# A change to a kernel

A Trainium2 kernel in Tile. Each change is traced through the code before it is run; then its result is given, and at the end why.

## The inputs

From the reference program:

~~~python
kernel_name = 'mk_adj_resnorm_d2_adj_128_c4e846'
def setup_inputs(seed: int = 0):
    np.random.seed(seed)
    _w = jnp.asarray
    def _rec_inputs():
        import jax
        import jax.numpy as jnp
        _gk = jax.random.key(seed)
        x = -0.0003929 + 0.9999 * jax.random.normal(jax.random.fold_in(_gk, 1), (16, 1024, 128), jnp.float32)
        _a = jax.random.bernoulli(jax.random.fold_in(_gk, 2), 0.015625, (1024, 1024))
        _a = jnp.logical_or(_a, jnp.swapaxes(_a, -1, -2))
        _a = jnp.logical_or(_a, jnp.eye(1024, dtype=bool))
        _af = _a.astype(jnp.float32)
        _af = _af * jax.random.uniform(jax.random.fold_in(_gk, 3), (1024, 1024), jnp.float32, 0.05, 0.00012207)
        adj = _af
        return x, adj
    x, adj = _rec_inputs()
    def _L0_gnn_setup():
        import jax, jax.numpy as jnp
        import numpy as np
        key = jax.random.key(seed)
        k1, k2, k3, k4 = jax.random.split(key, 4)
        B, N, F_in, F_out = (16, 8192, 128, 128)
        x = jax.random.normal(k1, (B, N, F_in), dtype=jnp.float32)
        adj = jax.random.uniform(k2, (N, N), dtype=jnp.float32) / N
        stdv = 1.0 / np.sqrt(F_in)
        weight = jax.random.uniform(k3, (F_in, F_out), dtype=jnp.float32, minval=-stdv, maxval=stdv)
        bias = jax.random.uniform(k4, (F_out,), dtype=jnp.float32, minval=-stdv, maxval=stdv)
        return {'x': x, 'adj': adj, 'weight': weight, 'bias': bias}
    _L0_gnn_all = _L0_gnn_setup()
    _L0_gnn_in = {k: v for k, v in _L0_gnn_all.items() if k in ('weight', 'bias', )}
    del _L0_gnn_all
    def _L1_gnn_setup():
        import jax, jax.numpy as jnp
        import numpy as np
        B, N, D = (32, 1024, 128)
        TIME_STEP = 5
        key = jax.random.key(seed)
        ks = jax.random.split(key, 12)
        s2 = 1.0 / np.sqrt(2 * D)
        s1 = 1.0 / np.sqrt(D)
        return {'input': jax.random.normal(ks[0], (B, N, D), jnp.float32), 'in_matrix': jax.random.uniform(ks[1], (N, N), jnp.float32), 'out_matrix': jax.random.uniform(ks[2], (N, N), jnp.float32), 'w3_w': jax.random.normal(ks[3], (D, 2 * D), jnp.float32) * s2, 'w3_b': jnp.zeros((D,), jnp.float32), 'u3_w': jax.random.normal(ks[4], (D, D), jnp.float32) * s1, 'u3_b': jnp.zeros((D,), jnp.float32), 'w4_w': jax.random.normal(ks[5], (D, 2 * D), jnp.float32) * s2, 'w4_b': jnp.zeros((D,), jnp.float32), 'w5_w': jax.random.normal(ks[6], (D, 2 * D), jnp.float32) * s2, 'w5_b': jnp.zeros((D,), jnp.float32), 'u5_w': jax.random.normal(ks[7], (D, D), jnp.float32) * s1, 'u5_b': jnp.zeros((D,), jnp.float32), 'time_step': TIME_STEP}
    _L1_gnn_all = _L1_gnn_setup()
    _L1_gnn_in = {k: v for k, v in _L1_gnn_all.items() if k in ('w3_w', 'w3_b', 'u3_w', 'u3_b', 'w4_w', 'w4_b', 'w5_w', 'w5_b', 'u5_w', 'u5_b', )}
    del _L1_gnn_all
    return {
        "x": x,
        "adj": adj,
        "L0_gnn_weight": _L0_gnn_in["weight"],
        "L0_gnn_bias": _L0_gnn_in["bias"],
        "L1_gnn_w3_w": _L1_gnn_in["w3_w"],
        "L1_gnn_w3_b": _L1_gnn_in["w3_b"],
        "L1_gnn_u3_w": _L1_gnn_in["u3_w"],
        "L1_gnn_u3_b": _L1_gnn_in["u3_b"],
        "L1_gnn_w4_w": _L1_gnn_in["w4_w"],
        "L1_gnn_w4_b": _L1_gnn_in["w4_b"],
        "L1_gnn_w5_w": _L1_gnn_in["w5_w"],
        "L1_gnn_w5_b": _L1_gnn_in["w5_b"],
        "L1_gnn_u5_w": _L1_gnn_in["u5_w"],
        "L1_gnn_u5_b": _L1_gnn_in["u5_b"],
    }
~~~

## The kernel

This version passes the check below. Parts that the changes do not touch are left out, as marked.

~~~python
from collections import deque
from contextlib import ExitStack, nullcontext
import concourse.bass as bass
import concourse.tile as tile
from concourse import mybir
from concourse.bass import ts
from concourse.masks import make_identity
from concourse._compat import with_exitstack
F32 = mybir.dt.float32
AF = mybir.ActivationFunctionType
ALU = mybir.AluOpType
EPS = 1e-5
STEPS = 5
QUAD = 4
@with_exitstack
def kernel_body(
    ctx: ExitStack,
    tc: tile.TileContext,
    x: bass.AP,
    adj: bass.AP,
    w0: bass.AP,
    b0: bass.AP,
# ... lines 23 to 33 left out
):
    nc = tc.nc
    B, N, D = x.shape
    P = 128
    C = N // P
    HALF = N // 2
    QT = N // 4
    SQ = 32
    CH = C // 2
    assert D == P and N == 1024 and B % QUAD == 0
    NQ = B // QUAD
    PSUM = bass.MemoryType.PSUM
    const = ctx.enter_context(tc.tile_pool(name="const", bufs=1))
    work = ctx.enter_context(tc.tile_pool(name="work", bufs=1))
    dram = ctx.enter_context(tc.tile_pool(name="dram", bufs=1, space=bass.MemoryType.DRAM))
    ps_m = ctx.enter_context(tc.tile_pool(name="ps_m", bufs=1, space=PSUM))
    rows = const.tile([P, QUAD, N], F32, name="rows")
    hid = const.tile([P, QUAD, N], F32, name="hid")
    agg = const.tile([P, QUAD, N], F32, name="agg")
    tsum = const.tile([P, 4, 2, HALF], F32, name="tsum")
    first = const.tile([P, 2, N], F32, name="first")
    hvs = const.tile([P, 2, HALF], F32, name="hvs")
    inner = [const.tile([P, 4, 2, QT], F32, name=f"inner{i}") for i in range(2)]
    ypad = [const.tile([P, N], F32, name=f"ypad{i}") for i in range(2)]
    z_of = [tsum[:, i].rearrange("p k x -> p (k x)") for i in (1, 0)]
    rh_of = [tsum[:, i].rearrange("p k x -> p (k x)") for i in (2, 3)]
    saved = dram.tile([B, P, N], F32, name="saved")
    turned = [dram.tile([16, P, 64], F32, name=f"turned{i}") for i in range(3)]
    closing = [dram.tile([16, P, 64], F32, name=f"closing{i}") for i in range(QUAD)]
    hidden = [dram.tile([16, P, 64], F32, name=f"hidden{i}") for i in range(QUAD)]
    seeded = [ps_m.tile([P, HALF], F32, name=f"seeded{i}") for i in range(2)]
    pb = ps_m.tile([P, HALF], F32, name="pb")
    turns = [0]
    def bank(name, i=None):
        if i is None:
            i = turns[0]
            turns[0] = (i + 1) % 3
        return ps_m.tile([P, HALF], F32, tag=f"g{i}", name=name)
    def as_rows(b, src):
        return src[b].rearrange("(p c) d -> p c d", c=C)
    def chunked(t):
        return t.rearrange("p (c d) -> p c d", c=C)
    def chunk_cols(t, c):
        return t.rearrange("p (n q c) -> p n c q", n=4, c=2)[:, c // 2, c % 2]
    def load(q, dst, src_of, ks=range(QUAD)):
        for k in ks:
            nc.sync.dma_start(dst[:, k], src_of(q * QUAD + k))
    def x_rows(b):
        return x[b].rearrange("(p c) d -> p (c d)", c=C)
    def saved_rows(b):
        return saved[b]
    queues = (nc.sync, nc.scalar)
# ... lines 86 to 94 left out
    power = const.tile([P, C], F32, name="power")
    nc.vector.memset(power, -0.5)
    warm = const.tile([P, 1], F32, name="warm")
    nc.scalar.copy(warm, power[:, :1])
    ident = const.tile([P, P], F32, name="ident")
    make_identity(nc, ident)
    blk = [const.tile([P, 2, CH, HALF], F32, name=f"a{i}") for i in range(2)]
    s1 = const.tile([P, CH, HALF], F32, name="s1")
    s2 = const.tile([P, CH, HALF], F32, name="s2")
    s4 = const.tile([P, CH, HALF], F32, name="s4")
    outer = {
        1: blk[0][:, 0], 2: blk[0][:, 1], 3: s4, 4: blk[1][:, 1], 5: s1, 6: s2, 7: blk[1][:, 0],
    }
    e12 = const.tile([P, 2, 4, 2, QT], F32, name="e12")
    extra = {n: const.tile([P, 3, 2, QT], F32, name=f"e{n}") for n in range(3, 8)}
    extra.update({1: e12[:, 0], 2: e12[:, 1]})
    def quarter(n, i, j):
        return outer[n][:, 2 * j : 2 * j + 2, ts(i, QT)]
    left = {}
    for n in outer:
        e = extra[n]
        left[n] = {
            1: quarter(n, 0, 0), 2: quarter(n, 0, 1), 3: e[:, 2], 4: quarter(n, 1, 1),
            5: e[:, 0], 6: e[:, 1], 7: e[:, 3] if n < 3 else quarter(n, 1, 0),
        }
    def left_sums(a11, a12, a21, a22, s1, s2, s3, s4, put=lambda op: op):
        put(nc.vector.tensor_add(s1, a21, a22))
        put(nc.vector.tensor_sub(s2, s1, a11))
        put(nc.vector.tensor_sub(s4, a12, s2))
        return put(nc.vector.tensor_sub(s3, a11, a21))
    def inner_left(n, *put):
        lt = left[n]
        left_sums(lt[1], lt[2], quarter(n, 1, 0), lt[4], lt[5], lt[6], lt[7], lt[3], *put)
    def inner_left_12():
        a = [[blk[0][:, :, 2 * j : 2 * j + 2, ts(i, QT)] for j in range(2)] for i in range(2)]
        return left_sums(*a[0], *a[1], e12[:, :, 0], e12[:, :, 1], e12[:, :, 3], e12[:, :, 2])
    def turn_adj(c):
        cols = raws[c].rearrange("p (q k) -> p k q", k=C)
        i, at = divmod(c, CH)
        for j in range(2):
            pt = bank(f"pt_adj_{c}_{j}")
            pt3 = pt.rearrange("p (k q) -> p k q", k=CH)
            for k in range(CH):
                op = nc.tensor.transpose(pt3[:, k, :], cols[:, j * CH + k, :], ident)
                if c < CH:
                    tc.keep_in_program_order(op)
            dst = blk[i][:, j, :, ts(at, P)]
            if j == 0 and i == 0:
                nc.vector.tensor_copy(dst, pt3)
            else:
                nc.scalar.copy(dst, pt3)
    for t in (pb, *seeded):
        for k in range(CH):
            nc.tensor.matmul(t[:, ts(k, P)], ident, ident, start=(k == 0), stop=True,
                             skip_group_check=True)
    for c in range(CH):
        turn_adj(c)
    last_left = inner_left_12()
    w0_sb = const.tile([P, D], F32, name="w0_sb")
    b0_bc = const.tile([P, D], F32, name="b0_bc")
    bias = const.tile([P, 8], F32, name="bias")
    bz = const.tile([P, 1], F32, name="bz")
    br = const.tile([P, 1], F32, name="br")
    bh = const.tile([P, 1], F32, name="bh")
    w_t = {n: const.tile([P, D], F32, name=f"{n}_t") for n in ("w3", "w4", "w5", "u3", "u5")}
    def layer0_weights():
        nc.sync.dma_start(w0_sb, w0)
        nc.sync.dma_start(b0_bc, bass.AP(tensor=b0.tensor, offset=b0.offset, ap=[[0, P], [1, D]]))
    raw_of = {
        "w3": (w3_w, hvs[:, 0, : 2 * D]), "w4": (w4_w, hvs[:, 0, 2 * D :]),
        "w5": (w5_w, hvs[:, 1, : 2 * D]), "u3": (u3_w, hvs[:, 1, 2 * D : 3 * D]),
        "u5": (u5_w, hvs[:, 1, 3 * D :]),
    }
    def load_layer1_weights():
        for j, v in enumerate((w3_b, w4_b, w5_b, u3_b, u5_b)):
            nc.sync.dma_start(bias[:, j : j + 1], v[:, None])
        for w, raw in raw_of.values():
            nc.sync.dma_start(raw, w)
    def layer1_weights():
        tc.keep_in_program_order(nc.vector.tensor_add(bz, bias[:, 0:1], bias[:, 3:4]))
        tc.keep_in_program_order(nc.vector.tensor_add(br, bias[:, 1:2], bias[:, 3:4]))
        tc.keep_in_program_order(nc.vector.tensor_add(bh, bias[:, 2:3], bias[:, 4:5]))
        for w, raw in raw_of.values():
            if w.shape[1] == 2 * D:
                tc.keep_in_program_order(
                    nc.vector.tensor_add(raw[:, :D], raw[:, :D], raw[:, D : 2 * D])
                )
    def turn_weights():
        for name, (_, raw) in raw_of.items():
            pt = bank(f"pt_{name}")
            tc.keep_in_program_order(nc.tensor.transpose(pt[:, :P], raw[:, :D], ident))
            nc.vector.tensor_copy(w_t[name], pt[:, :P])
    def layernorm(y, tag, store, now=False):
        n = y.shape[1]
        stats = work.tile([P, C, 6], F32, tag="stats", bufs=2, name=f"stats_{tag}")
        mv = work.tile([P, C, 2], F32, tag="mv", bufs=3, name=f"mv_{tag}")[:, :n]
        for c in range(n + 1):
            if c < n:
                pin(nc.vector.bn_stats(stats[:, c, :], y[:, c, :]))
            if c > 0:
                last_stats[0] = pin(nc.vector.bn_aggr(mv[:, c - 1, :], stats[:, c - 1, :]))
        rstd = work.tile([P, C], F32, tag="rstd", bufs=6, name=f"rstd_{tag}")[:, :n]
        shift = work.tile([P, C], F32, tag="shift", bufs=6, name=f"shift_{tag}")[:, :n]
        if now in (True, "DVE"):
            pin(nc.vector.tensor_scalar(rstd, mv[:, :, 1], EPS, None, ALU.add))
            pin(nc.vector.tensor_scalar(shift, mv[:, :, 0], -1.0, None, ALU.mult))
            nc.gpsimd.tensor_tensor(rstd, rstd, power[:, :n], ALU.pow)
            if now != "DVE":
                nc.gpsimd.tensor_tensor(shift, shift, rstd, ALU.mult)
        else:
            nc.gpsimd.tensor_scalar(rstd, mv[:, :, 1], EPS, None, ALU.add)
            nc.gpsimd.tensor_tensor(rstd, rstd, power[:, :n], ALU.pow)
            nc.gpsimd.tensor_tensor(shift, mv[:, :, 0], rstd, ALU.mult)
            nc.gpsimd.tensor_scalar(shift, shift, -1.0, None, ALU.mult)
        def apply(c):
            return nc.scalar.activation(
                y[:, c, :], y[:, c, :], AF.Identity,
                bias=shift[:, c : c + 1], scale=rstd[:, c : c + 1],
            )
        def put():
            nc.sync.dma_start(store, y)
        if now == "DVE":
            def step():
                for c in range(n):
                    pin(nc.vector.tensor_scalar(
                        y[:, c, :], y[:, c, :], shift[:, c : c + 1], rstd[:, c : c + 1],
                        ALU.add, ALU.mult,
                    ))
                put()
            return step
        elif now is True:
            for c in range(n):
                pin(apply(c))
            pin(nc.scalar.dma_start(store, y))
        else:
            for c in range(n):
                waiting.append((slot[0], lambda c=c: tc.keep_in_program_order(apply(c))))
            waiting.append((slot[0], put))
    last_stats, closed = [None], [None]
    waiting = deque()
    slot = [0]
    def drain(n, age=14, time=0):
        slot[0] += time
        while waiting and n > 0 and slot[0] - waiting[0][0] >= age:
            waiting.popleft()[1]()
            n -= 1
    def inner_sums(xs, dst):
        yield nc.vector.tensor_sub(dst[0], xs(0, 1), xs(0, 0))
        yield nc.vector.tensor_sub(dst[1], xs(1, 1), dst[0])
        yield nc.vector.tensor_sub(dst[2], xs(1, 1), xs(0, 1))
        yield nc.vector.tensor_sub(dst[3], xs(1, 0), dst[1])
    def blocks_of(src, ns):
        if ns in ((1, 2), (3,)):
            v = src.rearrange("p b (h j x) -> p b h j x", h=2, j=2)
            if ns == (1, 2):
                return lambda j, k: v[:, k, :, j]
            return lambda j, k: v[:, 2 + k, 1:2, j]
        at = {(6, 7): slice(1, 3), (5, 4): slice(0, 4, 3)}[ns]
        return lambda j, k: tsum[:, at, k, ts(j, QT)]
    def sums_of(src, ns, pinned=False):
        t = inner[0 if ns in ((1, 2), (6, 7)) else 1]
        for op in inner_sums(blocks_of(src, ns), [t[:, i, : len(ns)] for i in range(4)]):
            if pinned:
                tc.keep_in_program_order(op)
        return op
    def first_sums(src):
        return inner_sums(blocks_of(src, (1, 2)), [inner[0][:, i] for i in range(4)])
    def outer_sums(src, early=True, late=True, pinned=False):
        lo, hi = src[:, 0:2], src[:, 2:4]
        put = tc.keep_in_program_order if pinned else lambda op: op
        if early:
            put(nc.vector.tensor_sub(tsum[:, 2], hi[:, :, HALF:], hi[:, :, :HALF]))
            op = put(nc.vector.tensor_add(tsum[:, 1], tsum[:, 2], lo[:, :, :HALF]))
        if late:
            nc.vector.tensor_sub(tsum[:, 0], hi[:, :, :HALF], lo[:, :, :HALF])
            op = nc.vector.tensor_sub(tsum[:, 3], lo[:, :, HALF:], tsum[:, 1])
        return op
    def behind_closing():
        return tc.issue_after(closed[0].ins) if closed[0] else nullcontext()
    def chain(tag, src, turned, ns, results, hooks, order=(1, 5, 6, 2, 7, 3, 4)):
        xs = blocks_of(src, ns)
        t = inner[0 if ns in ((1, 2), (6, 7)) else 1]
        w = len(ns) * QT
        right = {
            1: xs(0, 0), 2: xs(1, 0), 3: xs(1, 1), 4: t[:, 3], 5: t[:, 0], 6: t[:, 1], 7: t[:, 2],
        }
# ... lines 281 to 285 left out
        pa = ps_m.tile([P, HALF], F32, tag="a", name=f"pa_{tag}")
        pc = ps_m.tile([P, HALF], F32, tag="c", name=f"pc_{tag}")
        fa, fb, fc = flat(pa), flat(pb), flat(pc)
        x11, x12, x21, x22 = results(0, 0), results(0, 1), results(1, 0), results(1, 1)
        after = {
            1: lambda: nc.scalar.copy(fb, fa),
            5: lambda: nc.scalar.copy(x22, fc),
            6: lambda: nc.scalar.copy(x12, fb),
            2: lambda: nc.scalar.copy(x11, fa),
            7: lambda: nc.vector.tensor_add(x22, fb, x22),
# ... lines 296 to 299 left out
        for item in order:
# ... lines 301 to 303 left out
            for o in part:
                n = ns[o]
                for c in range(2):
# ... lines 307 to 311 left out
                    if turned and a in (5, 6, 2) and ns in ((1, 2), (3,)) and o == c == 0:
                        tc.keep_in_program_order(product)
                    if item != a or (ns == (5, 4) and a == 4):
                        tc.keep_in_program_order(product)
            if o < len(ns) - 1:
                continue
            with tc.high_priority(), behind_closing():
                after[a]()
            drain(2 if len(ns) == 2 else 1, time=len(ns))
        for hook in hooks.get("end", ()):
            hook()
    def aggregate(tag, src, hooks, turned=True):
        c12 = agg[:, 2:4, :HALF]
        def two(t):
            return t.rearrange("p (k n) -> p k n", k=2)
        def into(t):
            v = t.rearrange("p o (k i n) -> p o k i n", k=2, i=2)
            return lambda i, k: v[:, :, k, i]
        chain(f"12_{tag}", src, turned, (1, 2), into(first), hooks.get(12, {}))
        if turned:
            sums_of(src, (3,), True)
            outer = outer_sums(src, True, False, True)
        inner_67 = sums_of(src, (6, 7), turned)
        with tc.issue_after(inner_67.ins) if turned else nullcontext():
            if turned:
                outer_sums(src, False)
            nc.vector.tensor_add(agg[:, 0:2, :HALF], two(first[:, 0]), two(first[:, 1]))
        with tc.issue_after(outer.ins) if turned else nullcontext():
            chain(
                f"3_{tag}", src, turned, (3,), lambda i, k: agg[:, 2 + k : 3 + k, ts(i, QT)],
                hooks.get(3, {}),
            )
        sums_of(src, (5, 4))
        p6, p7, p5, p4 = (src[:, k] for k in range(4))
        chain(f"67_{tag}", src, turned, (6, 7), into(src[:, 0:2]), hooks.get(67, {}))
        nc.vector.tensor_add(p6, p6, first[:, 0])
        nc.vector.tensor_add(p7, p7, p6)
        nc.vector.tensor_add(c12, c12, two(p6))
        chain(
            f"54_{tag}", src, turned, (5, 4), into(src[:, 2:4]), hooks.get(54, {}),
            order=(1, 5, 6, 2, 7, (3, (0,)), 4, (3, (1,))),
        )
        for dst, a, b in ((0, p7, p4), (1, p7, p4), (2, p7, p5), (3, p7, p5)):
            cols = ts(dst % 2, HALF)
            nc.vector.tensor_add(agg[:, dst, HALF:], a[:, cols], b[:, cols])
            if dst >= 2:
                nc.vector.tensor_add(agg[:, dst, :HALF], agg[:, dst, :HALF], p5[:, cols])
    def seed_bias():
        for po in seeded:
            with tc.high_priority():
                tc.keep_in_program_order(nc.scalar.copy(
                    po.rearrange("p (k d) -> p k d", k=CH),
                    b0_bc[:, None, :].broadcast_to([P, CH, D]),
                ))
    def project(q, k, y):
        b = q * QUAD + k
        y = chunked(y)
        for h in range(2):
# ... lines 370 to 381 left out
    in_order = tc.keep_in_program_order
    UNITS = [(k, h if k < 3 else 1 - h) for k in range(QUAD) for h in range(2)]
    part_of = [0, 1, 2]
    next_sums = [None]
    pus = {}
    def gate_first(tag, u, part=None, seed=True):
        k, h = UNITS[u]
        pu = bank(f"pu_{tag}_{k}_{h}", part if part is None else part_of[part])
        in_order(nc.tensor.matmul(
            pu, w_t["u3"], hid[:, k, ts(h, HALF)], start=True, stop=True, skip_group_check=True
        ))
        pus[u] = pu
        if seed:
            gate_seed(u)
    def gate_seed(u):
        pin(nc.scalar.copy(seeded[u % 2], pus[u]))
    def gates_begin(tag, n):
        for u in range(n):
            gate_first(tag, u, u, u < 2)
    def gate_r(u, rest=True):
        k, h = UNITS[u]
        rh, cols, pu = rh_of[k % 2], ts(h, HALF), pus.pop(u)
        in_order(nc.tensor.matmul(
            pu, w_t["w4"], agg[:, k, cols], start=False, stop=True, skip_group_check=True
        ))
        pin(nc.scalar.activation(rh[:, cols], pu, AF.Sigmoid, bias=br))
        if rest:
            gate_rh(u)
    def gate_rh(u):
        k, h = UNITS[u]
        rh, cols = rh_of[k % 2], ts(h, HALF)
        pin(nc.vector.tensor_mul(rh[:, cols], rh[:, cols], hid[:, k, cols]))
    def gate_z(u):
        k, h = UNITS[u]
        cols, pz = ts(h, HALF), seeded[u % 2]
        in_order(nc.tensor.matmul(
            pz, w_t["w3"], agg[:, k, cols], start=False, stop=True, skip_group_check=True
        ))
        pin(nc.scalar.activation(z_of[k % 2][:, cols], pz, AF.Sigmoid, bias=bz))
    def update_products(tag, k, h, part=None):
        cols = ts(h, HALF)
        ph = bank(f"ph_{tag}_{k}_{h}", part if part is None else part_of[part])
        in_order(nc.tensor.matmul(ph, w_t["w5"], agg[:, k, cols], start=True, stop=False))
# ... lines 425 to 427 left out
        return ph
    def update_half(tag, k, h, part=None, urgent=False):
        cols = ts(h, HALF)
        ph = update_products(tag, k, h, part)
        hv = rh_of[k % 2][:, cols]
        pin(nc.scalar.activation(hv, ph, AF.Tanh, bias=bh))
        pinned = in_order if urgent else pin
        if urgent and h == 1:
            next_sums[0] = first_sums(rows)
            pinned(next(next_sums[0]))
        pinned(nc.vector.tensor_sub(hv, hv, hid[:, k, cols]))
        pinned(nc.vector.tensor_mul(hv, hv, z_of[k % 2][:, cols]))
        pinned(nc.vector.tensor_add(hid[:, k, cols], hid[:, k, cols], hv))
        if urgent:
            pinned(turn_rows(k, h))
            for _ in range(2 - h):
                pinned(next(next_sums[0]))
            if h == 1:
                fetch_rows(2)
    def half_of(h):
        return (slice(None), 4) if h is None else (ts(h, HALF), 2)
    def between(k, h):
        return turned[k % 2] if h is None else turned[2][ts(h, 8)]
    def turn_rows(k, h=None, to=None):
        cols, n = half_of(h)
        to = between(k, h) if to is None else to
        t = ypad[k % 2][:, cols]
        op = nc.vector.transpose(
            t.rearrange("p (to n j c) -> p n to c j", to=4, n=n, c=2),
            hid[:, k, cols].rearrange("p (n to i c) -> p n to c i", to=4, n=n, c=2),
        )
        tc.keep_in_program_order(nc.sync.dma_start(
            to.rearrange("g p x -> p g x"), t.rearrange("p (g x) -> p g x", x=64)
        ))
        return op
    def fetch_rows(k, h=None, come=None, dst=None):
        cols, n = half_of(h)
        come = between(k, h) if come is None else come
        dst = rows[:, k] if dst is None else dst
        src = come.rearrange("(to n) (s j) x -> to j (n s) x", n=n, s=4)
        for to in range(4):
            tc.keep_in_program_order(nc.sync.dma_start(
                dst[ts(to, SQ), cols].rearrange("j (m x) -> j m x", x=64), src[to]
            ))
    def turn_hidden(k, y, stage):
        v = y.rearrange("p (n c a j) -> p a n c j", n=4, c=2, a=4)
        w = 4 // len(stage)
        for f, t in enumerate(stage):
            if w == 4:
                nc.vector.transpose(t.rearrange("p (a n i c) -> p a n c i", a=4, n=4, c=2), v)
            else:
                for a in range(w):
                    nc.vector.transpose(
                        t[:, ts(a, QT)].rearrange("p (n i c) -> p n c i", n=4, c=2),
                        v[:, w * f + a],
                    )
            nc.sync.dma_start(
                hidden[k][ts(f, 4 * w)].rearrange("g p x -> p g x"),
                t.rearrange("p (g x) -> p g x", x=64),
            )
    def fetch_hidden(k):
        src = hidden[k].rearrange("(a n) (b j) x -> a j (n b) x", a=4, b=4)
        for a in range(4):
            nc.sync.dma_start(
                hid[ts(a, SQ), k].rearrange("j (m x) -> j m x", x=64), src[a]
            )
    def to_hidden(k):
        turn_hidden(k, rows[:, k], [agg[:, 2 * (k % 2) + f, HALF:] for f in range(2)])
        fetch_hidden(k)
    def turn(name, k, h):
        pt = bank(name)
        pt3 = pt.rearrange("p (k q) -> p k q", k=CH)
        for c in range(CH):
            pin(nc.tensor.transpose(pt3[:, c, :], chunk_cols(hid[:, k], h * CH + c), ident))
        return pt3
    def finish_half(q, k, h, y):
        cols = ts(h, CH)
        pt = turn(f"pt1_{q * QUAD + k}_{h}", k, h)
        with tc.high_priority():
            pin(nc.vector.tensor_add(y[:, cols, :], pt, y[:, cols, :]))
    def finish(q, k, y):
        for h in range(2):
            finish_half(q, k, h, chunked(y))
    def normalize(q, k, y, now=False):
        b = q * QUAD + k
        layernorm(chunked(y), f"1_{b}", as_rows(b, out), now)
    def normalize_part(q, k, cols, y, now):
# ... lines 515 to 517 left out
        )
    def call(f, *args):
        return lambda: f(*args)
    def projections(q):
# ... lines 522 to 525 left out
        hooks = {a: [call(project, q, k, ys[k])] for k, a in enumerate((5, 2, 3, "end"))}
# ... lines 527 to 529 left out
        for at in (ts(0, CH // 2), ts(1, CH // 2)):
# ... lines 531 to 540 left out
        put = tc.keep_in_program_order
# ... lines 542 to 548 left out
    def turn_rest():
        for c in range(CH, C):
            turn_adj(c)
            if c % 2:
                outer_s1(c // 2 - 2)
    def outer_s1(at):
        cols = ts(at, QT)
        nc.vector.tensor_add(s1[:, :, cols], outer[7][:, :, cols], outer[4][:, :, cols])
    def outer_left():
        put = tc.keep_in_program_order
# ... lines 559 to 561 left out
    for q in range(NQ):
        room = rooms[q % 2]
        hooks = {}
        if q == 0:
# ... lines 566 to 569 left out
            }
            hooks[67] = {1: [call(inner_left, 5), call(inner_left, 4)]}
            layer0_weights()
            with tc.issue_after(last_left.ins):
                sums_of(rows, (1, 2))
        else:
            hooks[12] = projections(q - 1)
            hooks[12][6] += [call(sums_of, room, (3,)), call(outer_sums, room, False, True)]
        def fetch(q=q):
            drain(99, 0)
            if q == 0:
                for dst, b in [(hid[:, k], QUAD + k) for k in range(QUAD)] + [
                    (ypad[k], k) for k in range(2)
                ]:
                    tc.keep_in_program_order(nc.gpsimd.dma_start(dst, x_rows(b)))
                load_layer1_weights()
                return
            for k in range(2):
                nc.sync.dma_start(ypad[k], x_rows(q * QUAD + k))
            if q + 1 < NQ:
                load(q + 1, rooms[(q + 1) % 2], x_rows)
            else:
                load(0, rows, saved_rows)
        def ahead(room):
            sums_of(room, (1, 2))
            outer_sums(room, True, False)
        hooks.setdefault(67, {})["end"] = [fetch]
        hooks[54] = {7: [call(ahead, rooms[(q + 1) % 2])]}
        if q == 1:
            hooks[54][5] = [layer1_weights]
            hooks[54][4] = [turn_weights]
        if q == 0:
            with tc.issue_after(last_left.ins):
                aggregate(f"x{q}", room, hooks, False)
        else:
# ... lines 605 to 620 left out
    def ending(q, tag):
        strict[0] = True
        for k in range(QUAD):
            if k > 0:
                for f in (gate_first, None):
                    for u in (2 * k, 2 * k + 1):
                        if f:
                            f(tag, u)
                        else:
                            gate_r(u)
                            gate_z(u)
                if k < QUAD - 1:
                    drain(99, 0)
                finish(q, k - 1, rows[:, k - 1])
                if k < QUAD - 1:
                    normalize(q, k - 1, rows[:, k - 1])
            if k < QUAD - 1:
                for h in range(2):
                    update_half(tag, k, h)
        z, rh = z_of[k % 2], rh_of[k % 2]
        y = rows[:, k]
        rest = [t.rearrange("p a b c -> p (a b c)")[:, :HALF] for t in inner]
        for h in (1, 0):
            cols = ts(h, HALF)
            nc.gpsimd.tensor_mul(rest[h], z[:, cols], hid[:, k, cols])
            nc.gpsimd.tensor_sub(rest[h], hid[:, k, cols], rest[h])
        pieces = {1: [slice(HALF, N)], 0: [slice(0, QT), slice(QT, HALF)]}
        ph = {h: update_products(tag, k, h) for h in (1, 0)}
        for h in (1, 0):
            drain(5 if h else 4, 0)
            normalize_part(q, k - 1, ts(1 - h, CH), rows[:, k - 1], False)
            for cols in pieces[h]:
                at = slice(cols.start % HALF, (cols.stop - 1) % HALF + 1)
                pin(nc.scalar.activation(rh[:, cols], ph[h][:, at], AF.Tanh, bias=bh))
                pin(nc.vector.tensor_mul(rh[:, cols], rh[:, cols], z[:, cols]))
        drain(99, 0)
        steps = []
        for cols in (slice(CH, C), slice(0, 2), slice(2, CH)):
            h, n = cols.start // CH, cols.stop - cols.start
            pt3 = bank(f"pt_end_{cols.start}").rearrange("p (c d) -> p c d", c=CH)[:, :n]
            for part, src in enumerate((rest[h], rh[:, ts(h, HALF)])):
                v = src.rearrange("p (n q c) -> p n c q", n=2, c=2)
                for c in range(n):
                    at = cols.start % CH + c
                    pin(nc.tensor.matmul(
                        pt3[:, c, :], v[:, at // 2, at % 2], ident,
                        start=(part == 0 and c == 0), stop=(part == 1), skip_group_check=True,
                    ))
            pin(nc.vector.tensor_add(chunked(y)[:, cols], pt3, chunked(y)[:, cols]))
            steps.append(normalize_part(q, k, cols, y, True if h else "DVE"))
        for step in steps[1:]:
            step()
    for q in range(NQ):
        for s in range(STEPS):
# ... lines 675 to 690 left out
            else:
                hooks = {54: {}}
            last = s == STEPS - 1
            end = last and q == NQ - 1
            k = s if q else s - 1
            if q < NQ - 1 and 0 <= k < QUAD:
                hooks[3] = {1: [call(next_load, q + 1, k)]}
                hooks[67] = {1: [call(next_turn, k)]}
            if q > 0 and s > 0:
                hooks.setdefault(67, {})[5] = [call(close_load, q - 1, s - 1)]
                hooks[54] = {6: [call(close, q - 1, s - 1)]}
            if q == s == 0:
                hooks[54][3, (0,)] = [call(gates_begin, tag, 3)]
            hooks[54][4] = [call(gate_r, 0, False)]
            hooks[54][3, (1,)] = [call(gate_z, 0)]
            aggregate(tag, rows, hooks, s > 0)
            if end:
                load(q, rows, saved_rows)
            elif last:
                load(q + 1, rows, saved_rows)
            with behind_closing():
                gate_rh(0)
            if not end:
                gate_seed(2)
            gate_r(1)
            gate_z(1)
            if end:
                turns[0] = part_of[2]
                ending(q, tag)
                break
            def updated(k):
                if last:
                    turn_rows(k, None, closing[k])
                    fetch_hidden(k)
                elif k < 3:
                    turn_rows(k)
                    if k < 2:
                        fetch_rows(k)
            def step_update(u, part):
                k, h = UNITS[u]
                if last and u == 4:
                    sums_of(rows, (1, 2))
                    sums_of(rows, (3,))
                update_half(tag, k, h, part, not last and k == 3)
                if u % 2:
                    updated(k)
            for u in range(3, 8):
                gate_first(tag, u, (u - 3) % 3)
                step_update(u - 3, (u - 2) % 3)
                gate_r(u - 1)
                gate_z(u - 1)
            step_update(5, 2)
            gate_r(7)
            gate_z(7)
            step_update(6, 0)
            step_update(7, 1)
            part_of.insert(0, part_of.pop())
            then = f"{q}_{s + 1}" if not last else f"{q + 1}_0"
            gates_begin(then, 2 if q == NQ - 1 and s == STEPS - 2 else 3)
            if not last:
                fetch_rows(3, 1)
                fetch_rows(3, 0)
_INS = [
    "x", "adj", "L0_gnn_weight", "L0_gnn_bias",
    "L1_gnn_w3_w", "L1_gnn_w3_b", "L1_gnn_u3_w", "L1_gnn_u3_b", "L1_gnn_w4_w", "L1_gnn_w4_b",
    "L1_gnn_w5_w", "L1_gnn_w5_b", "L1_gnn_u5_w", "L1_gnn_u5_b",
]
_OUTS = [((16, 1024, 128), "float32")]
def kernel(**inputs):
# ... lines 760 to 766 left out
    for name in _INS:
        a = _np.ascontiguousarray(inputs[name])
        arrays[f"in_{name}_dram"] = a
        args.append(nc.dram_tensor(f"in_{name}_dram", a.shape, _mybir.dt.from_np(a.dtype), kind="ExternalInput").ap())
    for i, (shape, dtype) in enumerate(_OUTS):
        dt = _mybir.dt.from_np(_np.dtype(dtype))
        args.append(nc.dram_tensor(f"out_{i}_dram", shape, dt, kind="ExternalOutput").ap())
# ... lines 774 to 779 left out
~~~

## The check

Each version is built for the chip and then run in the instruction-level simulator with its race detector on. The run must end, and the outputs must be finite and agree with the reference within bounds. A version can fail by a data race, a semaphore race, a deadlock, NaN or inf, wrong values, a read of memory that it has not written, or a refusal by the build. The simulator fills memory that was never written with NaN and refuses most reads of bytes that still belong to an earlier tile. Tile gives a tile its slot at its first write; tiles of one tag take their slots in the order in which the code first writes them, while other ready work may be reordered; a deadlock over slots is found when the kernel is built.

## Change 1, to the kernel above

~~~diff
--- before.py
+++ after.py
@@ -58,7 +58,7 @@
     z_of = [tsum[:, i].rearrange("p k x -> p (k x)") for i in (1, 0)]
     rh_of = [tsum[:, i].rearrange("p k x -> p (k x)") for i in (2, 3)]
     saved = dram.tile([B, P, N], F32, name="saved")
-    turned = [dram.tile([16, P, 64], F32, name=f"turned{i}") for i in range(3)]
+    turned = [dram.tile([16, P, 64], F32, name=f"turned{i}") for i in range(QUAD)]
     closing = [dram.tile([16, P, 64], F32, name=f"closing{i}") for i in range(QUAD)]
     hidden = [dram.tile([16, P, 64], F32, name=f"hidden{i}") for i in range(QUAD)]
     seeded = [ps_m.tile([P, HALF], F32, name=f"seeded{i}") for i in range(2)]
@@ -105,7 +105,8 @@
     outer = {
         1: blk[0][:, 0], 2: blk[0][:, 1], 3: s4, 4: blk[1][:, 1], 5: s1, 6: s2, 7: blk[1][:, 0],
     }
-    e12 = const.tile([P, 2, 4, 2, QT], F32, name="e12")
+    e12 = const.tile([P, 2, 3, 2, QT], F32, name="e12")
+    start3 = hvs.rearrange("p n (o q) -> p n o q", o=2)
     extra = {n: const.tile([P, 3, 2, QT], F32, name=f"e{n}") for n in range(3, 8)}
     extra.update({1: e12[:, 0], 2: e12[:, 1]})
     def quarter(n, i, j):
@@ -115,7 +116,7 @@
         e = extra[n]
         left[n] = {
             1: quarter(n, 0, 0), 2: quarter(n, 0, 1), 3: e[:, 2], 4: quarter(n, 1, 1),
-            5: e[:, 0], 6: e[:, 1], 7: e[:, 3] if n < 3 else quarter(n, 1, 0),
+            5: e[:, 0], 6: e[:, 1], 7: start3[:, n - 1] if n < 3 else quarter(n, 1, 0),
         }
     def left_sums(a11, a12, a21, a22, s1, s2, s3, s4, put=lambda op: op):
         put(nc.vector.tensor_add(s1, a21, a22))
@@ -127,7 +128,11 @@
         left_sums(lt[1], lt[2], quarter(n, 1, 0), lt[4], lt[5], lt[6], lt[7], lt[3], *put)
     def inner_left_12():
         a = [[blk[0][:, :, 2 * j : 2 * j + 2, ts(i, QT)] for j in range(2)] for i in range(2)]
-        return left_sums(*a[0], *a[1], e12[:, :, 0], e12[:, :, 1], e12[:, :, 3], e12[:, :, 2])
+        return left_sums(*a[0], *a[1], e12[:, :, 0], e12[:, :, 1], start3, e12[:, :, 2])
+    def settle_left_12():
+        for n in (1, 2):
+            nc.scalar.copy(quarter(n, 1, 0), left[n][7])
+            left[n][7] = quarter(n, 1, 0)
     def turn_adj(c):
         cols = raws[c].rearrange("p (q k) -> p k q", k=C)
         i, at = divmod(c, CH)
@@ -156,7 +161,10 @@
     bz = const.tile([P, 1], F32, name="bz")
     br = const.tile([P, 1], F32, name="br")
     bh = const.tile([P, 1], F32, name="bh")
-    w_t = {n: const.tile([P, D], F32, name=f"{n}_t") for n in ("w3", "w4", "w5", "u3", "u5")}
+    w_t = {n: const.tile([P, D], F32, name=f"{n}_t") for n in ("u3", "u5")}
+    split = const.tile([P, 10, D], F32, name="split")
+    SPLIT = {"w4": 0, "w3": 2, "w5": 4}
+    gate_left = {a: split[:, i] for a, i in {1: 0, 2: 1, 3: 9, 4: 3, 5: 6, 6: 7, 7: 8}.items()}
     def layer0_weights():
         nc.sync.dma_start(w0_sb, w0)
         nc.sync.dma_start(b0_bc, bass.AP(tensor=b0.tensor, offset=b0.offset, ap=[[0, P], [1, D]]))
@@ -179,11 +187,33 @@
                 tc.keep_in_program_order(
                     nc.vector.tensor_add(raw[:, :D], raw[:, :D], raw[:, D : 2 * D])
                 )
+                low, high = raw[:, None, :64], raw[:, None, 64:D]
+                tc.keep_in_program_order(nc.vector.tensor_copy(
+                    raw[:, D : 2 * D].rearrange("p (e x) -> p e x", e=2),
+                    high.broadcast_to([P, 2, 64]),
+                ))
+                tc.keep_in_program_order(nc.vector.tensor_copy(high, low))
     def turn_weights():
         for name, (_, raw) in raw_of.items():
             pt = bank(f"pt_{name}")
-            tc.keep_in_program_order(nc.tensor.transpose(pt[:, :P], raw[:, :D], ident))
-            nc.vector.tensor_copy(w_t[name], pt[:, :P])
+            if name in w_t:
+                tc.keep_in_program_order(nc.tensor.transpose(pt[:, :P], raw[:, :D], ident))
+                nc.vector.tensor_copy(w_t[name], pt[:, :P])
+                continue
+            for f in range(2):
+                tc.keep_in_program_order(
+                    nc.tensor.transpose(pt[:, ts(f, P)], raw[:, ts(f, P)], ident)
+                )
+            i = SPLIT[name]
+            nc.vector.tensor_copy(
+                split[:, i : i + 2], pt[:, : 2 * P].rearrange("p (f d) -> p f d", f=2)
+            )
+        left_sums(*(split[:, i] for i in (0, 1, 2, 3, 6, 7, 8, 9)))
+    def whole_weights():
+        for to, (name, i) in enumerate(SPLIT.items(), 6):
+            for f in range(2):
+                nc.scalar.copy(split[ts(f, 64), to], split[ts(f, 64), i + f])
+            w_t[name] = split[:, to]
     def layernorm(y, tag, store, now=False):
         n = y.shape[1]
         stats = work.tile([P, C, 6], F32, tag="stats", bufs=2, name=f"stats_{tag}")
@@ -238,11 +268,11 @@
         while waiting and n > 0 and slot[0] - waiting[0][0] >= age:
             waiting.popleft()[1]()
             n -= 1
-    def inner_sums(xs, dst):
-        yield nc.vector.tensor_sub(dst[0], xs(0, 1), xs(0, 0))
-        yield nc.vector.tensor_sub(dst[1], xs(1, 1), dst[0])
-        yield nc.vector.tensor_sub(dst[2], xs(1, 1), xs(0, 1))
-        yield nc.vector.tensor_sub(dst[3], xs(1, 0), dst[1])
+    def inner_sums(xs, dst, engine=nc.vector):
+        yield engine.tensor_sub(dst[0], xs(0, 1), xs(0, 0))
+        yield engine.tensor_sub(dst[1], xs(1, 1), dst[0])
+        yield engine.tensor_sub(dst[2], xs(1, 1), xs(0, 1))
+        yield engine.tensor_sub(dst[3], xs(1, 0), dst[1])
     def blocks_of(src, ns):
         if ns in ((1, 2), (3,)):
             v = src.rearrange("p b (h j x) -> p b h j x", h=2, j=2)
@@ -320,7 +350,7 @@
             drain(2 if len(ns) == 2 else 1, time=len(ns))
         for hook in hooks.get("end", ()):
             hook()
-    def aggregate(tag, src, hooks, turned=True):
+    def aggregate(tag, src, hooks, turned=True, pairs=False):
         c12 = agg[:, 2:4, :HALF]
         def two(t):
             return t.rearrange("p (k n) -> p k n", k=2)
@@ -351,11 +381,18 @@
             f"54_{tag}", src, turned, (5, 4), into(src[:, 2:4]), hooks.get(54, {}),
             order=(1, 5, 6, 2, 7, (3, (0,)), 4, (3, (1,))),
         )
+        sums = gate_sums(0, nc.vector) if pairs else iter(())
         for dst, a, b in ((0, p7, p4), (1, p7, p4), (2, p7, p5), (3, p7, p5)):
             cols = ts(dst % 2, HALF)
             nc.vector.tensor_add(agg[:, dst, HALF:], a[:, cols], b[:, cols])
-            if dst >= 2:
+            if dst == 0:
+                next(sums, None)
+            elif dst == 1:
+                deque(sums, 0)
+            else:
                 nc.vector.tensor_add(agg[:, dst, :HALF], agg[:, dst, :HALF], p5[:, cols])
+        if pairs:
+            deque(gate_sums(1, nc.gpsimd), 0)
     def seed_bias():
         for po in seeded:
             with tc.high_priority():
@@ -444,21 +481,131 @@
                 pinned(next(next_sums[0]))
             if h == 1:
                 fetch_rows(2)
+    SIDES = ((0, 1), (1, 0))
+    z_to = (z_of, [agg[:, k] for k in range(2)])
+    r_to = (rh_of, [first[:, k] for k in range(2)])
+    gate_right = (
+        first.rearrange("p a (b x) -> p (a b) x", b=2),
+        inner[1].rearrange("p i o q -> p i (o q)"),
+    )
+    steps_of_h = inner[0].rearrange("p i o q -> p i (o q)")
+    BANKS = (
+        {"pa": ("g0", "g1"), "pc": ("s0", "s1"), "pb": ("b", "c"), "ph0": ("g2", "a"),
+         "ph1": ("g0", "g1")},
+        {"pa": ("s0", "s1"), "pc": ("b", "c"), "pb": ("g2", "a"), "ph0": ("g0", "g1"),
+         "ph1": ("s0", "s1")},
+    )
+    held = {}
+    standing = {"s0": seeded[0], "s1": seeded[1], "b": pb}
+    def take(tag, p, role):
+        held[p, role] = [
+            standing[i] if i in standing
+            else ps_m.tile([P, HALF], F32, tag=i, name=f"{role}_{tag}_{2 * p + e}")
+            for e, i in enumerate(BANKS[p][role])
+        ]
+        return held[p, role]
+    def side(p, j):
+        return ts(SIDES[p][j], HALF)
+    def gate_sums(p, engine):
+        return inner_sums(
+            lambda i, j: agg[:, 2 * p + i, side(p, j)],
+            [gate_right[p][:, i] for i in range(4)], engine,
+        )
+    def steps_along(p):
+        for e in range(2):
+            h = hid[:, 2 * p + e]
+            nc.gpsimd.tensor_sub(steps_of_h[:, 2 * p + e], h[:, side(p, 1)], h[:, side(p, 0)])
+    def seed_pair(tag, p, role):
+        for e, t in enumerate(take(tag, p, role)):
+            k = 2 * p + e
+            h = hid[:, k, side(p, 0)] if role == "pa" else steps_of_h[:, k]
+            in_order(nc.tensor.matmul(
+                t, w_t["u3"], h, start=True, stop=True, skip_group_check=True
+            ))
+    def times_h(p, e, cols):
+        r = r_to[p][e][:, cols]
+        nc.vector.tensor_mul(r, r, hid[:, 2 * p + e, cols])
+    def gate_product(tag, p, a):
+        n1, n2 = side(p, 0), side(p, 1)
+        right = {1: agg[:, 2 * p, n1], 2: agg[:, 2 * p + 1, n1], 3: agg[:, 2 * p + 1, n2]}
+        right.update({a: gate_right[p][:, i] for i, a in enumerate((5, 6, 7, 4))})
+        role = {1: "pa", 2: "pa", 5: "pc", 3: "pc"}.get(a, "pb")
+        for e in range(2):
+            at = ts(e, 64)
+            in_order(nc.tensor.matmul(
+                held[p, role][e], gate_left[a][at], right[a][at], start=False, stop=True,
+                skip_group_check=True,
+            ))
+        if a == 1:
+            take(tag, p, "pb")
+        for e in range(2):
+            pa, pb_, pc = (held[p, i][e] for i in ("pa", "pb", "pc"))
+            z, r = z_to[p][e], r_to[p][e]
+            if a == 1:
+                nc.scalar.copy(pb_, pa)
+            elif a == 5:
+                nc.scalar.copy(z[:, n2], pc)
+            elif a == 6:
+                nc.scalar.copy(r[:, n2], pb_)
+            elif a == 2:
+                nc.scalar.activation(r[:, n1], pa, AF.Sigmoid, bias=br)
+                times_h(p, e, n1)
+            elif a == 3:
+                nc.vector.tensor_add(r[:, n2], pc, r[:, n2])
+                nc.scalar.activation(r[:, n2], r[:, n2], AF.Sigmoid, bias=br)
+                times_h(p, e, n2)
+            elif a == 7:
+                nc.vector.tensor_add(z[:, n2], pb_, z[:, n2])
+                nc.scalar.activation(z[:, n2], z[:, n2], AF.Sigmoid, bias=bz)
+            else:
+                nc.scalar.activation(z[:, n1], pb_, AF.Sigmoid, bias=bz)
+    def carry(tag, p, j):
+        to = take(tag, p, f"ph{j}")
+        for f in range(2):
+            for e in range(2):
+                at = ts(e, 64)
+                in_order(nc.tensor.matmul(
+                    to[e], split[at, SPLIT["w5"] + f], agg[at, 2 * p + f, side(p, j)],
+                    start=(f == 0), stop=True, skip_group_check=True,
+                ))
+    def gates_of_pair(tag, p):
+        for a in (1, None, 2, 5, 6, 3, 7, None, 4):
+            if a is None:
+                carry(tag, p, int((p, "ph0") in held))
+            else:
+                gate_product(tag, p, a)
+    def reset_products(p, j):
+        for e in range(2):
+            in_order(nc.tensor.matmul(
+                held[p, f"ph{j}"][e], w_t["u5"], r_to[p][e][:, side(p, j)], start=False,
+                stop=True, skip_group_check=True,
+            ))
+    def update(p, j, e, put=lambda op: op):
+        cols, k = side(p, j), 2 * p + e
+        hv = rh_of[e][:, cols]
+        nc.scalar.activation(hv, held[p, f"ph{j}"][e], AF.Tanh, bias=bh)
+        nc.gpsimd.tensor_sub(hv, hv, hid[:, k, cols])
+        put(nc.vector.tensor_mul(hv, hv, z_to[p][e][:, cols]))
+        put(nc.vector.tensor_add(hid[:, k, cols], hid[:, k, cols], hv))
     def half_of(h):
         return (slice(None), 4) if h is None else (ts(h, HALF), 2)
     def between(k, h):
-        return turned[k % 2] if h is None else turned[2][ts(h, 8)]
-    def turn_rows(k, h=None, to=None):
+        return turned[k] if h is None else turned[k][ts(h, 8)]
+    def turn_rows(k, h=None, to=None, paired=False):
         cols, n = half_of(h)
-        to = between(k, h) if to is None else to
         t = ypad[k % 2][:, cols]
         op = nc.vector.transpose(
             t.rearrange("p (to n j c) -> p n to c j", to=4, n=n, c=2),
             hid[:, k, cols].rearrange("p (n to i c) -> p n to c i", to=4, n=n, c=2),
         )
-        tc.keep_in_program_order(nc.sync.dma_start(
-            to.rearrange("g p x -> p g x"), t.rearrange("p (g x) -> p g x", x=64)
-        ))
+        t = t.rearrange("p (g x) -> p g x", x=64)
+        if paired:
+            p, e = divmod(k, 2)
+            moves = [(between(2 * p + f, h)[:, ts(e, 64)], t[ts(f, 64)]) for f in range(2)]
+        else:
+            moves = [(between(k, h) if to is None else to, t)]
+        for to, t in moves:
+            tc.keep_in_program_order(nc.sync.dma_start(to.rearrange("g p x -> p g x"), t))
         return op
     def fetch_rows(k, h=None, come=None, dst=None):
         cols, n = half_of(h)
@@ -492,8 +639,26 @@
                 hid[ts(a, SQ), k].rearrange("j (m x) -> j m x", x=64), src[a]
             )
     def to_hidden(k):
-        turn_hidden(k, rows[:, k], [agg[:, 2 * (k % 2) + f, HALF:] for f in range(2)])
+        p, e = divmod(k, 2)
+        for f in range(2):
+            t = agg[:, 2 * (k % 2) + f, HALF:]
+            v = rows[:, 2 * p + f].rearrange("p (n c e a j) -> p e a n c j", n=4, c=2, e=2, a=2)
+            for a in range(2):
+                nc.vector.transpose(
+                    t[:, ts(a, QT)].rearrange("p (n i c) -> p n c i", n=4, c=2), v[:, e, a]
+                )
+            nc.sync.dma_start(
+                hidden[k][ts(f, 8)].rearrange("g p x -> p g x"),
+                t.rearrange("p (g x) -> p g x", x=64),
+            )
         fetch_hidden(k)
+    def load_pairs(q):
+        for p in range(2):
+            for f in range(2):
+                dst = rows[:, 2 * p + f].rearrange("p (c e x) -> p c e x", c=C, e=2)
+                for e in range(2):
+                    src = saved[q * QUAD + 2 * p + e].rearrange("p (c f x) -> p c f x", c=C, f=2)
+                    nc.sync.dma_start(dst[:, :, e], src[:, :, f])
     def turn(name, k, h):
         pt = bank(name)
         pt3 = pt.rearrange("p (k q) -> p k q", k=CH)
@@ -578,6 +743,7 @@
         def fetch(q=q):
             drain(99, 0)
             if q == 0:
+                settle_left_12()
                 for dst, b in [(hid[:, k], QUAD + k) for k in range(QUAD)] + [
                     (ypad[k], k) for k in range(2)
                 ]:
@@ -589,7 +755,7 @@
             if q + 1 < NQ:
                 load(q + 1, rooms[(q + 1) % 2], x_rows)
             else:
-                load(0, rows, saved_rows)
+                load_pairs(0)
         def ahead(room):
             sums_of(room, (1, 2))
             outer_sums(room, True, False)
@@ -699,57 +865,70 @@
             if q > 0 and s > 0:
                 hooks.setdefault(67, {})[5] = [call(close_load, q - 1, s - 1)]
                 hooks[54] = {6: [call(close, q - 1, s - 1)]}
-            if q == s == 0:
-                hooks[54][3, (0,)] = [call(gates_begin, tag, 3)]
-            hooks[54][4] = [call(gate_r, 0, False)]
-            hooks[54][3, (1,)] = [call(gate_z, 0)]
-            aggregate(tag, rows, hooks, s > 0)
             if end:
+                hooks[54][4] = [call(gate_r, 0, False)]
+                hooks[54][3, (1,)] = [call(gate_z, 0)]
+                aggregate(tag, rows, hooks)
                 load(q, rows, saved_rows)
-            elif last:
-                load(q + 1, rows, saved_rows)
-            with behind_closing():
-                gate_rh(0)
-            if not end:
-                gate_seed(2)
-            gate_r(1)
-            gate_z(1)
-            if end:
+                with behind_closing():
+                    gate_rh(0)
+                gate_r(1)
+                gate_z(1)
                 turns[0] = part_of[2]
                 ending(q, tag)
                 break
-            def updated(k):
+            hooks[54][5] = [call(steps_along, 0), call(steps_along, 1)]
+            hooks[54][3, (0,)] = [call(seed_pair, tag, 0, "pa")]
+            hooks[54][4] = [call(seed_pair, tag, 0, "pc")]
+            aggregate(tag, rows, hooks, s > 0, True)
+            if last:
+                load_pairs(q + 1)
+            final = q == NQ - 1 and s == STEPS - 2
+            gates_of_pair(tag, 0)
+            for j in range(2):
+                reset_products(0, j)
+                for e in range(2):
+                    update(0, j, e)
+            for k in range(2):
                 if last:
                     turn_rows(k, None, closing[k])
                     fetch_hidden(k)
-                elif k < 3:
-                    turn_rows(k)
-                    if k < 2:
-                        fetch_rows(k)
-            def step_update(u, part):
-                k, h = UNITS[u]
-                if last and u == 4:
-                    sums_of(rows, (1, 2))
-                    sums_of(rows, (3,))
-                update_half(tag, k, h, part, not last and k == 3)
-                if u % 2:
-                    updated(k)
-            for u in range(3, 8):
-                gate_first(tag, u, (u - 3) % 3)
-                step_update(u - 3, (u - 2) % 3)
-                gate_r(u - 1)
-                gate_z(u - 1)
-            step_update(5, 2)
-            gate_r(7)
-            gate_z(7)
-            step_update(6, 0)
-            step_update(7, 1)
-            part_of.insert(0, part_of.pop())
-            then = f"{q}_{s + 1}" if not last else f"{q + 1}_0"
-            gates_begin(then, 2 if q == NQ - 1 and s == STEPS - 2 else 3)
+                else:
+                    turn_rows(k, None, None, not final)
             if not last:
-                fetch_rows(3, 1)
-                fetch_rows(3, 0)
+                for k in range(2):
+                    fetch_rows(k)
+            seed_pair(tag, 1, "pa")
+            seed_pair(tag, 1, "pc")
+            gates_of_pair(tag, 1)
+            if final:
+                whole_weights()
+            if last:
+                sums_of(rows, (1, 2))
+                sums_of(rows, (3,))
+                for j in range(2):
+                    reset_products(1, j)
+                    for e in range(2):
+                        update(1, j, e)
+                for k in (2, 3):
+                    turn_rows(k, None, closing[k])
+                    fetch_hidden(k)
+            else:
+                sums = first_sums(rows)
+                for j in range(2):
+                    reset_products(1, j)
+                in_order(next(sums))
+                for j, h in enumerate(SIDES[1]):
+                    for e in range(2):
+                        update(1, j, e, in_order)
+                    in_order(next(sums))
+                    for k in (2, 3):
+                        in_order(turn_rows(k, h, None, not final))
+                    for k in (2, 3):
+                        fetch_rows(k, h)
+                in_order(next(sums))
+            if final:
+                gates_begin(f"{q}_{s + 1}", 2)
 _INS = [
     "x", "adj", "L0_gnn_weight", "L0_gnn_bias",
     "L1_gnn_w3_w", "L1_gnn_w3_b", "L1_gnn_u3_w", "L1_gnn_u3_b", "L1_gnn_w4_w", "L1_gnn_w4_b",
~~~

### Trace

1. Hunks in order.
   - `turned`: 3 to 4 DRAM tiles.
   - `e12`: 4 to 3 entries per n. `start3` is a view of `hvs`, and `left[n][7]` for n of 1 and 2 points there.
   - `settle_left_12`: ScalarE copies S3 into `quarter(n,1,0)` at the end of q=0's 67 chain.
   - `w_t` keeps u3 and u5. New `split` [P,10,D] with `SPLIT` and `gate_left`. `layer1_weights`, `turn_weights` and `whole_weights` fill them.
   - `inner_sums` takes an engine.
   - `aggregate` takes `pairs` and emits `gate_sums` for both pairs.
   - A large block of pair functions: `BANKS`, `held`, `standing`, `take`, `seed_pair`, `gate_product`, `carry`, `gates_of_pair`, `reset_products`, `update`. PSUM tags are g0, g1, g2, a, c, plus `s0` and `s1` (seeded) and `b` (pb).
   - `turn_rows`, `between`, `to_hidden` and `load_pairs`: new paired layout through DRAM.
   - The step loop is rewritten around these.

2. SBUF space. `e12` loses 2·2·256·4 = 4096 bytes. `split` adds 5120 and three `w_t` tiles drop 1536. The net is 512 bytes less, so space closes.

3. `start3`: is `hvs` overwritten before S3 is consumed? `start3` is hvs as [P,2,2,256], which matches e12's [P,2,2,QT] slice. The raw weights go into `hvs` by `load_layer1_weights()`, traced in `fetch` after `settle_left_12()`. The copies read `hvs` first and Tile tracks that overlap. Is `quarter(n,1,0)` (A21) still needed? `inner_left_12` reads it earlier; other readers, such as the outer sums in `outer_left`, are partly left out. That remains open and is not used.

4. Weight split. For w3, w4 and w5, `raw` columns become [low, low, high, high] after the two copies: `high.broadcast_to` fills D:2D, then `tensor_copy(high, low)` fills 64:128. Transposing columns f·128.. puts feature half f on partitions 0-63 and again on 64-127. `split[:, i+f]` is therefore half f duplicated, as `gate_left[a][at]` needs. `left_sums` over indices (0,1,2,3,6,7,8,9) gives S1=6, S2=7, S3=8, S4=9, which agrees with `gate_left`.

5. Gate algebra. With T from `gate_sums` (5,6,7,4 at 0..3): pa = u3·h1 + P1, copied to pb. pa then gains P2 and gives r at n1. pc = u3·(h2−h1) + P5 is copied to z at n2. pb gains P6 and is copied to r at n2. pc gains P3, and the sum into r at n2 is P1+P6+P5+P3+u3·h2. pb gains P7, added to z at n2; then P4 gives z at n1. All four are the right Winograd outputs.

6. Written bits and row tiles. The K=64 matmuls of `gate_product` use partitions 0-63 into bank list entry 0 and 64-127 into entry 1, which are different banks. Seeds use start=True over 512 columns. `pb` is seeded by ScalarE, and its banks were last written by matmuls that together covered all 512 columns, so their bits are set. New GpSimd operations touch SBUF only. These points close.

7. Bank hand-over in the first step, q=0, s=0, p=0. `held` is empty. `seed_pair(...,"pa")` takes g0,g1; "pc" uses s0,s1. Product 1 takes "pb" = b,c. The first `None` calls `carry(tag, p, int((p, "ph0") in held))`: the key is absent, so j=0 and `ph0` takes g2,a. After products 2,5,6,3,7 the second `None` finds the key, so j=1 and `ph1` takes g0,g1, whose pa tiles were last read by product 2's sigmoid. p=1 goes the same way: ph0 takes g0,g1 and ph1 uses s0,s1. Step 0 is consistent.

8. Second step, q=0, s=1. Is the key removed between steps? `held = {}` stands once, before the q and s loops. `take` only assigns `held[p, role] = [...]`; `seed_pair`, `gate_product` and `carry` call it, and beyond that `gate_product`, `gates_of_pair`, `reset_products` and `update` only read. No printed line pops or clears it. The name is new, so an unchanged left-out line cannot clear it either. Hence (0,"ph0") is present at the first `None`, and both carries have j=1.

9. Consequence at that first `None`. `carry(...,1)` creates new tiles of tags g0,g1 and writes them with `in_order` matmuls. The slots of g0,g1 belong to this step's `pa`. `pa` still has product 2 to come: its matmul into `held[p,"pa"]` and the sigmoid reading it. Those matmuls are also `in_order`, behind the carry. The pool has bufs=1. The carry waits for pa's release, and the release waits for a matmul kept behind the carry: a cycle.

10. Is there an even earlier cycle? `reset_products(0, 0)` in s=1 uses `held[0,"ph0"]`, which is still step 0's pair on g2 and a. A tile is released only after all its accessors, so step 0's tag-`a` tile stays live into the gates of step 1. Between them `chain` for s=1 makes `pa = ps_m.tile(..., tag="a")` and must write it before the aggregation that feeds those gates finishes. That new tile needs the slot that the later `reset_products` still uses, and that accessor depends on gate outputs derived from `agg`. This is a cycle through data, with no reordering escape, and comes before step 9's. The left-out part of `chain` does not matter, because the two `tile` lines and the entries 1 and 2 of `after`, which read `pa`, are printed.

11. Remaining places. `w_t["w5"]` in `ending` is set by `whole_weights` first. `first_sums` yields four operations and is advanced 1+2+1 times. `turn_rows` paired moves are [16,P,64] sliced to 64 partitions, with matching shapes. In `turn_rows` with `closing`, `paired` stays False. No operand refusal appears at trace time.

12. Weighing. Layout, algebra and space hold where the lines are visible. The stale `held` key makes every gate step after the first choose the wrong carry and keeps an old tile of tags `a` and g2 alive across a chain that needs the slot. Wrong values would follow if it ran, but the slot cycle is certain on every schedule and is met while the kernel is built. The forecast is a deadlock over PSUM slots.

Verdict before the run: it deadlocks (chance of passing: 4 in 100).

### Result

The version deadlocked.

~~~text
DeadlockException: Deadlock detected!
Tile pb_0_0_2_2047 (needed by I-2049, InstTensorCopy from kernel.py::545) is waiting for a slot of tag 'g2' of pool 'ps_m' (bufs=1); all of that tag's slots are held by ph0_0_0_0_1962.
Tile pb_0_0_3_2048 (needed by I-2050, InstTensorCopy from kernel.py::545) is waiting for a slot of tag 'a' of pool 'ps_m' (bufs=1); all of that tag's slots are held by ph0_0_0_1_1963.
If the tiles on a line above must be live at the same time, raise bufs= for their tag or give some of them another tag.
  line 953, in kernel: with _tile.TileContext(nc) as tc:
~~~

## Trying a fix

Step 8's stale (0,"ph0") key and step 10's late reset_products(0, 0) explain why ph0_0_0_0_1962 and its partner 1963 still hold g2 and a. The first waiters are pb_0_0_2_2047 and pb_0_0_3_2048, pair 1 of that step. Each call must number its own carries.

~~~diff
--- before.py
+++ after.py
@@ -570,7 +570,8 @@
                 ))
     def gates_of_pair(tag, p):
+        sides = iter(range(2))
         for a in (1, None, 2, 5, 6, 3, 7, None, 4):
             if a is None:
-                carry(tag, p, int((p, "ph0") in held))
+                carry(tag, p, next(sides))
             else:
                 gate_product(tag, p, a)
~~~

Every call of gates_of_pair now carries side 0 and then side 1, so both ph pairs are fresh in each step and release after their own update. The bank hand-over of step 7 then repeats in every step that calls `gates_of_pair`, with the same eight banks and no added SBUF. Later steps, the paired layout through DRAM and the switch to the closing step have not yet been built, and left-out lines could hide a second fault. A pass is more likely than not. Chance of passing: 80 in 100.

The patched version passed the check.

The pass confirms that numbering the carries inside each call removes the deadlock; the patched version was not run on a chip. It cures the fault for the check and gives up nothing of the change. Two phrases go too far. "Each call must number its own carries": removing the key between steps would also renew the choice. "both ph pairs are fresh": pair 1's `ph1` uses the standing `seeded` tiles.

## Why change 1 failed

A tile's slot is free only after all its accessors, and with bufs=1 the next tile of the tag waits for that; this is Tile's release rule. Before the change a `ph` tile was a local that `update_products` returned for the same unit's update, and the `pu` tiles left their dictionary by `pus.pop(u)`. After that update, or after the `gate_r` that makes that pop, no handle was left through which the tile could be used again.

On a chip. The build stops while the instructions are being ordered, so no program exists and nothing reaches a chip.

The trace in hindsight. The first forecast, a deadlock over PSUM slots, was right. Step 8 decided it with the stale key, and step 10 found the mechanism: step 0's tiles are kept live by the next step's `reset_products`.

Step 10 names the `chain` tile of tag `a` in s=1 as waiter. The reported waiters come earlier, pair 1's `pb` tiles of s=0. The late `reset_products` closes that cycle too: its matmuls are kept in program order behind pair 1's matmuls of s=0, which need those `pb` tiles.

Step 7's "Step 0 is consistent" holds for the choice of j but not for the slots, since those `pb` tiles wait in that very step. Taken alone the hand-over is sound, as the patched version's pass bears out; what spoils it is the use in the next step.

Step 9's second cycle, `ph1` taking g0 and g1 while `pa` still awaits product 2, follows from the code but was not reported by the build. The patched version lacks it, since its first carry is j=0.

Step 3's doubt about readers of A21 rested on left-out lines; the patched version's pass settles it for the simulator.

To carry over. When a trace-time dictionary of tiles outlives one trip of a loop and a branch tests whether a key is present, trace the second trip. A stale handle used there extends the old tile's life over every request for its tag made in between, including requests in the first trip.
